# Finer update schedule for the last thirty-odd edge groups, an early path for the next-to-last node block, and reordered PSUM accumulation, counts and zero fills in the GNN kernel

A Trainium2 kernel in Tile, reviewed for correctness before it was run.

## The reference

~~~python
import numpy as np
import jax
import jax.numpy as jnp
def _softmax(x, axis=-1):
    return jax.nn.softmax(x, axis=axis)
def _gelu(x):
    return jax.nn.gelu(x, approximate=True)
def _silu(x):
    return jax.nn.silu(x)
def _sigmoid(x):
    return jax.nn.sigmoid(x)
def _layernorm(x, axis=-1, eps=1e-05):
    m = jnp.mean(x, axis=axis, keepdims=True)
    v = jnp.var(x, axis=axis, keepdims=True)
    return (x - m) / jnp.sqrt(v + eps)
def _scatter_add(tgt, idx, src, axis=0):
    return tgt.at[idx].add(src)
def _segment_sum(src, seg, n):
    return jax.ops.segment_sum(src, seg, n)
kernel_name = 'mk_gnn_resnorm_d1_gnn_r8_f4eb6c'
def setup_inputs(seed: int=0):
    np.random.seed(seed)
    _w = jnp.asarray
    def _rec_inputs():
        import jax
        import jax.numpy as jnp
        _gk = jax.random.key(seed)
        x = -0.0005121 + 1.001 * jax.random.normal(jax.random.fold_in(_gk, 1), (12500, 64), jnp.float32)
        src = jax.random.randint(jax.random.fold_in(_gk, 2), (200000,), 0, 12500, jnp.int32)
        dst = jnp.minimum((12500 * jax.random.uniform(jax.random.fold_in(_gk, 3), (200000,)) ** 2.0).astype(jnp.int32), 99999)
        _o = jnp.argsort(dst, stable=True)
        src = src[_o]
        dst = dst[_o]
        edge_attr_32 = 0.000216709 + 1.00012 * jax.random.normal(jax.random.fold_in(_gk, 12), (200000, 32), jnp.float32)
        return (x, src, dst, edge_attr_32)
    x, src, dst, edge_attr_32 = _rec_inputs()
    def _L0_gnn_setup():
        import jax, jax.numpy as jnp
        import numpy as np
        N_NODES = 6250
        N_EDGES = 100000
        D_NODE = 64
        D_EDGE = 32
        D_HID = 128
        def _mlp(x, W1, b1, W2, b2):
            return jax.nn.relu(x @ W1 + b1) @ W2 + b2
        key = jax.random.key(seed)
        ks = jax.random.split(key, 12)
        inp = {'nodes': jax.random.normal(ks[0], (N_NODES, D_NODE), dtype=jnp.float32), 'row': jax.random.randint(ks[1], (N_EDGES,), 0, N_NODES, dtype=jnp.int32), 'col': jax.random.randint(ks[2], (N_EDGES,), 0, N_NODES, dtype=jnp.int32), 'edge_features': jax.random.normal(ks[3], (N_EDGES, D_EDGE), dtype=jnp.float32)}
        d_in_msg = 2 * D_NODE + D_EDGE
        inp['mW1'] = jax.random.normal(ks[4], (d_in_msg, D_HID), dtype=jnp.float32) / np.sqrt(d_in_msg)
        inp['mb1'] = jnp.zeros((D_HID,), dtype=jnp.float32)
        inp['mW2'] = jax.random.normal(ks[5], (D_HID, D_NODE), dtype=jnp.float32) / np.sqrt(D_HID)
        inp['mb2'] = jnp.zeros((D_NODE,), dtype=jnp.float32)
        d_in_upd = 2 * D_NODE
        inp['uW1'] = jax.random.normal(ks[6], (d_in_upd, D_HID), dtype=jnp.float32) / np.sqrt(d_in_upd)
        inp['ub1'] = jnp.zeros((D_HID,), dtype=jnp.float32)
        inp['uW2'] = jax.random.normal(ks[7], (D_HID, D_NODE), dtype=jnp.float32) / np.sqrt(D_HID)
        inp['ub2'] = jnp.zeros((D_NODE,), dtype=jnp.float32)
        return inp
    _L0_gnn_all = _L0_gnn_setup()
    _L0_gnn_in = {k: v for k, v in _L0_gnn_all.items() if k in ('mW1', 'mb1', 'mW2', 'mb2', 'uW1', 'ub1', 'uW2', 'ub2')}
    del _L0_gnn_all
    return {'x': x, 'src': src, 'dst': dst, 'edge_attr_32': edge_attr_32, 'L0_gnn_mW1': _L0_gnn_in['mW1'], 'L0_gnn_mb1': _L0_gnn_in['mb1'], 'L0_gnn_mW2': _L0_gnn_in['mW2'], 'L0_gnn_mb2': _L0_gnn_in['mb2'], 'L0_gnn_uW1': _L0_gnn_in['uW1'], 'L0_gnn_ub1': _L0_gnn_in['ub1'], 'L0_gnn_uW2': _L0_gnn_in['uW2'], 'L0_gnn_ub2': _L0_gnn_in['ub2']}
def reference(x, src, dst, edge_attr_32, L0_gnn_mW1, L0_gnn_mb1, L0_gnn_mW2, L0_gnn_mb2, L0_gnn_uW1, L0_gnn_ub1, L0_gnn_uW2, L0_gnn_ub2):
    import jax
    import jax.numpy as jnp
    def _L0_gnn_ref(nodes, row, col, edge_features, mW1, mb1, mW2, mb2, uW1, ub1, uW2, ub2):
        import jax, jax.numpy as jnp
        import numpy as np
        N_NODES = 6250
        N_EDGES = 100000
        D_NODE = 64
        D_EDGE = 32
        D_HID = 128
        def _mlp(x, W1, b1, W2, b2):
            return jax.nn.relu(x @ W1 + b1) @ W2 + b2
        msg_in = jnp.concatenate([nodes[row], nodes[col], edge_features], axis=-1)
        messages = _mlp(msg_in, mW1, mb1, mW2, mb2)
        aggregated = jax.ops.segment_sum(messages, col, num_segments=nodes.shape[0])
        upd_in = jnp.concatenate([nodes, aggregated], axis=-1)
        return _mlp(upd_in, uW1, ub1, uW2, ub2)
    x = _layernorm(x + _L0_gnn_ref(x, src, dst, edge_attr_32, L0_gnn_mW1, L0_gnn_mb1, L0_gnn_mW2, L0_gnn_mb2, L0_gnn_uW1, L0_gnn_ub1, L0_gnn_uW2, L0_gnn_ub2), axis=-1)
    return x
_drawn_inputs = setup_inputs
def setup_inputs(seed=0):
    import zlib
    import numpy as np
    out = dict(_drawn_inputs(seed))
    spreads = {'L0_gnn_mb1': (0.0, 0.1),
     'L0_gnn_mb2': (0.0, 0.1),
     'L0_gnn_ub1': (0.0, 0.311),
     'L0_gnn_ub2': (0.0, 0.1)}
    factors = {}
    for name, (base, spread) in spreads.items():
        noise = np.random.default_rng([zlib.crc32(name.encode()), seed]).standard_normal(out[name].shape)
        drawn = base * np.exp(spread * noise) if base else spread * noise
        out[name] = jnp.asarray(drawn.astype(out[name].dtype))
    for name, factor in factors.items():
        out[name] = (out[name] * factor).astype(out[name].dtype)
    return out
~~~

## The kernel before

This version passed the check below.

Parts that the change does not touch are left out, as marked.

~~~python
from contextlib import ExitStack
import numpy as np
import concourse.bass as bass
import concourse.tile as tile
from concourse import mybir
from concourse.masks import make_identity
from concourse._compat import with_exitstack
F32 = mybir.dt.float32
I32 = mybir.dt.int32
AF = mybir.ActivationFunctionType
ALU = mybir.AluOpType
AX = mybir.AxisListType
ET = mybir.EngineType
P = 128
N, D, DE, DH = 12500, 64, 32, 128
E = 200000
EPS = 1e-5
NB = -(-N // P)
NPAD = NB * P
NT = -(-E // P)
SUB = 6
SUP = 12
NSUP = -(-NT // SUP)
NTP = NSUP * SUP
EPAD = NTP * P
NSUB = -(-NT // SUB)
WIN = 32
TPP = -(-NTP // P)
EBULK = TPP * P * P
PADDST = -100000
PADWIN = 1000000
EK, SK = (0, P - DE), (DE, DE + WIN)
ROWB = 9
XG = 10
NCH = 8
HB = NCH // 2
EARLY = NCH * P
GE = 26
BS = 11
UB = 4
NCOL = (-(-N // P) + UB) * P
UN = 448
UW = UN + WIN
ONE = D - 1
LS = 8
def shared(g):
    return next((n for n in (12, 6, 4, 3, 2) if n * 2 * N * P * (g + 1) <= (WIN - 8) * E * NSUP), 1)
def opener(t):
    return t - t % SUP % shared(t // SUP)
def listed(s):
    return sorted({opener(t) for t in range(s * SUB, (s + 1) * SUB)})
LISTS = [t for s in range(NSUP * SUP // SUB) for t in (listed(s) + [listed(s)[-1]] * LS)[:LS]]
XCOLS = NB * P
XBASE = 8320
U8 = mybir.dt.uint8
YBASE = XBASE + 4 * XCOLS
BEGIN, FINAL = 11, 255
RATES = 0.47, 0.42
SWING = 0.04
def progress(s, early=0.0):
    s = max(s + 1 - BEGIN, 0)
    return s * (RATES[0] + (RATES[1] - RATES[0]) * s / (2 * NSUB)) + (early if s else 0.0)
COPIED = []
for s in range(NSUB):
    while min(progress(s), progress(s, -SWING if s % 2 else SWING)) >= len(COPIED) + 1 and s + 3 < FINAL:
        COPIED.append(s + 3)
LAST = 4 * (N - 1)
ACTS, CHUNK = 68, 8
def updates():
    def node(s):
        return N * min(1.0, s * SUB * P / E) ** 2
    at = [0]
    for s in range(1, NSUB):
        if s > at[-1] and node(s + 1) - node(at[-1]) > UN - WIN:
            at.append(s)
    return at
UPD = updates()
UL = min(UB, -(-int(N * (1 - (UPD[-1] * SUB * P / E) ** 2) + WIN) // P)) * P
@with_exitstack
def gnn_kernel(ctx: ExitStack, tc: tile.TileContext, x1T, x, eT, e_rows, src, src_row, dst, dst_row, wlist, wrow, wnext, whalf,
               mW1, mb1, mW2, mb2, uW1, ub1, uW2, ub2, out):
    nc = tc.nc
    const = ctx.enter_context(tc.tile_pool(name="const", bufs=1))
    dram = ctx.enter_context(tc.tile_pool(name="dram", bufs=1, space=bass.MemoryType.DRAM))
    psum = ctx.enter_context(tc.tile_pool(name="psum", bufs=2, space=bass.MemoryType.PSUM))
    A = dram.tile([NPAD, DH], F32, name="tab_a")
    B = dram.tile([NPAD, DH], F32, name="tab_b")
    B0 = dram.tile([EARLY, DH], F32, name="tab_b0")
    BF = mybir.dt.bfloat16
    K = len(UPD)
    xtop = const.tile([P, XCOLS], F32, name="xtop")
    xbot = const.tile([P, XCOLS], F32, name="xbot")
    src_s = const.tile([P, NT], I32, name="src_s")
    wint = const.tile([1, len(LISTS)], I32, name="wint")
    past = const.tile([1, 1], F32, name="past")
    col_a = const.tile([P, 2, P, 2], I32, name="col_a")
    w1b = const.tile([P, DH], F32, name="w1b")
    b1 = const.tile([P, DH], F32, name="b1")
    sums_s = [const.tile([P, UW], F32, name=f"sums_s{k}") for k in range(2)]
    xw = [const.tile([P, UB * P], F32, name=f"xw{k}") for k in range(2)]
    hT = const.tile([DH, UB * P], F32, name="hTu")
    rhs = [const.tile([P, SUP // 2, DH], F32, name=f"rhs{k}") for k in range(2)]
    operand = [const.tile([P, SUP // 2, P], F32, name=f"l{k}") for k in range(3)]
    w1a = const.tile([P, DH], F32, name="w1a")
    w2 = const.tile([DH, D], F32, name="w2")
    b2c = const.tile([D, 1], F32, name="b2c")
    u1a = const.tile([D, DH], F32, name="u1a")
    uz = const.tile([P, DH], F32, name="uz")
    ub1_s = const.tile([DH, 1], F32, name="ub1_s")
    u2 = const.tile([DH, D], F32, name="u2")
    ux = const.tile([P, D], F32, name="ux")
    w2u = const.tile([DH, DH], F32, name="w2u")
    ident = const.tile([P, P], F32, name="ident")
    eps = const.tile([P, 1], F32, name="eps")
    ones = const.tile([P, 1], F32, name="ones")
    slot_i = const.tile([P, WIN], I32, name="slot_i")
    pidx_i = const.tile([P, 1], I32, name="pidx_i")
    pidx = const.tile([P, 1], F32, name="pidx")
    one = const.tile([P, 1], BF, name="one")
    zero_b = const.tile([P, UW], BF, name="zero_b")
    cpool = ctx.enter_context(tc.tile_pool(name="cpsum", bufs=1, space=bass.MemoryType.PSUM))
    cps = cpool.tile([P, WIN + SUP], F32, name="cps")
    slot = cps[:, :WIN]
    drc = const.tile([P, NT], F32, name="drc")
    flag_i = const.tile([1, 1], I32, name="flag_i")
    usup = const.tile([1, K], I32, name="usup")
    ustep = const.tile([1, K], I32, name="ustep")
    woff = const.tile([1, len(LISTS)], I32, name="woff")
    wh = const.tile([P, NTP // 2], I32, name="wh")
    wa = const.tile([SUP, NSUP], I32, name="wa")
    wb = const.tile([SUP, NSUP], I32, name="wb")
    rows = ctx.enter_context(tc.tile_pool(name="rows", bufs=ROWB))
    xg = {}
    def frees(s):
        a = (XG + 1) // 2 + s - XG - ROWB
        return min(2 * a + 1, XG - 1) if a < (XG + 1) // 2 else XG + a - (XG + 1) // 2
    def tiles(s):
        return range(s * SUB, min((s + 1) * SUB, NT))
    def gathered_tiles(s):
        return tiles(s)[:SUB - 2 * (s in COPIED)]
    def gather(s):
        if s >= XG or s % 2 == 0:
            buf = rows.tile([P, SUB, DH], F32, name="xg")
        else:
            buf = xg[s - 1][0]
        if s < XG:
            a = buf.rearrange("p k (b d) -> p (k b) d", d=D)[:, s % 2 * SUB:(s % 2 + 1) * SUB, :]
        else:
            a = buf.rearrange("p (b k) d -> p k b d", b=2)
        for i, t in enumerate(gathered_tiles(s)):
            nc.gpsimd.indirect_dma_start(
                out=a[:, i, :] if s < XG else a[:, i // 2, i % 2, :], out_offset=None, in_=A[:, :] if s >= XG else x[:, :],
                in_offset=bass.IndirectOffsetOnAxis(ap=src_s[:, t:t + 1], axis=0))
        xg[s] = buf, a
    with tc.tile_pool(name="sup", bufs=2) as sup, tc.tile_pool(name="work", bufs=2) as work, tc.manual_schedule():
        L, S, SB, xs, hs, pcs, sums = {}, {}, {}, {}, {}, {}, {}
        pt = psum.tile([P, SUB // 2, P], F32, name="pt", tag="sums")
        def loadd(g):
# ... lines 159 to 165 left out
        def select(g, at=None):
# ... lines 167 to 177 left out
            s = sup.tile([P, SUP, WIN], F32, name="sel")
# ... lines 179 to 207 left out
        def transpose(s):
            a = xg.pop(s)[1]
            xt = work.tile([P, SUB // 2, P], F32, name="xt", bufs=1)
# ... lines 211 to 214 left out
        def columns_list():
            cols = work.tile([P, 2, 2, P], I32, name="cols", tag="tb")
# ... lines 217 to 224 left out
        def portion(s, total, early=(0.0, 0.0)):
            found = []
            for j, c in enumerate(COPIED):
                lo, hi = (min(max(int((progress(s + d, early[d + 1]) - j) * total / 2 + 1e-6) * 2, 0), total) for d in (-1, 0))
                if lo < hi:
                    if c not in xc:
                        xc[c] = work.tile([P, P], F32, name="xc")
# ... lines 232 to 254 left out
        def quota(s):
            if s not in quotas:
                early = [-SWING if (s + d) % 2 else SWING for d in (-1, 0)]
                quotas[s] = [(o, c, ACTS + e) for o, c, lo, hi in portion(s, P - ACTS, early) for e in range(lo, hi, 2)]
            return quotas[s]
        def fetch(todo, n):
            ready = []
            while todo and n:
                o, c, a = todo[0]
                m = min(len([t for t in todo if t[1] == c]), n // 2)
                del todo[:m]
                n -= 2 * m
                ready += [(o, *x) for x in addresses(c, a, a + 2 * m, ET.DVE)]
            return ready
        def join(ready):
            for o, e, top, bot in ready:
# ... lines 271 to 274 left out
        def parts(n):
            if n == SUB:
                return [(slice(0, 2), SUB // 2)]
            return [(slice(b, b + 1), (n - b + 1) // 2) for b in range(2) if n > b]
        def edge_part(s):
            n = len(tiles(s))
            g, j = divmod(s, SUP // SUB)
            pc = psum.tile([P, 2, 4, DH], F32, name="pc")[:, :, :SUB // 2]
            for i in range(n):
                k, b = divmod(i, 2)
                q, m = 64 * b, j * SUB // 2 + k
                w = m if shared(g) == 1 else (j * SUB + i) // shared(g)
                copied = s in COPIED and i >= SUB - 2
                nc.tensor.matmul(pc[:, b, k, :], L[g][q:q + 64, m, :], rhs[g % 2][q:q + 64, w, :],
                                 start=s >= XG or k == 0, stop=s >= XG and not copied)
                if copied:
                    nc.tensor.matmul(pc[:, b, k, :], xc[s][q:q + 64], w1a[q:q + 64], start=False, stop=True)
            pcs[s] = pc
        def node_part(s):
            n = len(tiles(s))
            pc = pcs.pop(s)
            h = work.tile([P, 2, SUB // 2, DH], F32, name="h")
            if s < XG:
                xt = xs.pop(s)
                for i in range(n):
                    k, b = divmod(i, 2)
                    q = 64 * b
                    nc.tensor.matmul(pc[:, b, k, :], xt[q:q + 64, k, :], w1a[q:q + 64], start=False,
                                     stop=i + 2 >= n)
                nc.scalar.activation(h, pc, AF.Relu)
            else:
                a = xg.pop(s)[0].rearrange("p (b k) f -> p b k f", b=2)
                m = SUB // 2 - (s in COPIED)
                todo = quota(s)
                if n == SUB:
                    nc.vector.tensor_tensor(pc[:, :, :m], pc[:, :, :m], a[:, :, :m], op=ALU.add)
                    ready = fetch(todo, CHUNK - 2 * (s in COPIED))
                    nc.vector.tensor_scalar(h, pc, 0.0, None, op0=ALU.max)
                else:
                    for b, m in parts(n):
                        nc.vector.tensor_tensor(pc[:, b, :m], pc[:, b, :m], a[:, b, :m], op=ALU.add)
                        nc.vector.tensor_scalar(h[:, b, :m], pc[:, b, :m], 0.0, None, op0=ALU.max)
                    ready = []
                join(ready + fetch(todo, CHUNK))
            hs[s] = h
        def opened(u):
            ps = psum.tile([DH, UW], F32, name="sums")
            pn = psum.tile([1, UW], F32, name="cnt", bufs=1)
            nc.tensor.matmul(ps, zero_b[:, :P], zero_b, start=True, stop=False)
            sums[u] = ps, pn
        def collect(s):
            n = len(tiles(s))
            g, j = divmod(s, SUP // SUB)
            k0 = j * SUB
            u = period[s]
            ends = s == NSUB - 1 or period[s + 1] != u
            if s == 0 or period[s - 1] != u:
                opened(u)
            ps, pn = sums[u]
            h = hs.pop(s)
            at = [t for t in listed(s) if t < NT]
            _, ws = nc.values_load_multi_w_load_instructions(
                woff[0:1, s * LS:s * LS + len(at)], engines=[ET.PE], min_val=0, max_val=UW - WIN,
                skip_runtime_bounds_check_because="they are limited to this")
            ws = [ws[at.index(opener(t))] for t in tiles(s)]
            for i in range(n):
                nc.tensor.matmul(ps[:, bass.ds(ws[i], WIN)], h[:, i % 2, i // 2, :], S[g][:, k0 + i, :],
                                 start=False, stop=ends and i == n - 1)
            if s == 0 or period[s - 1] != u:
                nc.tensor.matmul(pn, zero_b[:, 0:1], zero_b, start=True, stop=False)
            for i in range(n):
                nc.tensor.matmul(pn[:, bass.ds(ws[i], WIN)], one, SB[g][:, k0 + i, :, 1], start=False,
                                 stop=ends and i == n - 1)
        def carry(u):
            d = nc.values_load(ustep[0:1, u:u + 1], engines=[ET.PE], min_val=0, max_val=UW - WIN,
                               skip_runtime_bounds_check_because="they are limited to this")
            ps, pn = sums[u]
            nc.tensor.matmul(ps[:, :WIN], ident, sums_s[(u - 1) % 2][:, bass.ds(d, WIN)], start=False, stop=False)
            nc.tensor.matmul(pn[:, :WIN], ident[:, 0:1], xw[(u - 1) % 2][:, bass.ds(d, WIN)], start=False, stop=False)
        def close(u):
            ps, pn = sums.pop(u)
            nc.scalar.copy(sums_s[u % 2], ps)
            nc.scalar.copy(xw[u % 2][0:1, :UW], pn)
        us = {}
        def width(u):
            return UN if u + 1 < K else UL
        def blocks(u):
            return UB if u + 1 < K else UL // P
        def columns(u):
            n0 = nc.values_load(usup[0:1, u:u + 1], engines=[ET.SP], min_val=0, max_val=N - 1,
                                skip_runtime_bounds_check_because="destinations are node numbers")
            nc.sync.dma_start(xw[u % 2][ONE:, :width(u)], x1T[:, bass.ds(n0, width(u))])
            us[u] = n0
        def update(u):
            n = width(u)
            pu = psum.tile([DH, UN], F32, name="pu", tag="pc")[:, :n]
            nc.tensor.matmul(pu, w2u, sums_s[u % 2][:, :n], start=True, stop=False)
            nc.tensor.matmul(pu, uz, xw[u % 2][:, :n], start=False, stop=True)
            pus[u] = pu
        def activated(u):
            nc.scalar.activation(hT[:, :width(u)], pus.pop(u), AF.Relu, bias=ub1_s)
        pus = {}
        def residual(u):
            py = psum.tile([P, UB, D], F32, name="py", tag="pc")
            for i in range(blocks(u)):
                nc.tensor.matmul(py[:, i], xw[u % 2][:, i * P:(i + 1) * P], ux, start=True, stop=False)
                nc.tensor.matmul(py[:, i], hT[:, i * P:(i + 1) * P], u2, start=False, stop=True)
            ys[u] = py
        def evacuate(u):
            y = work.tile([P, UB, D], F32, name="y")
            nc.scalar.copy(y, ys[u])
            ys[u] = y
        def statistics(u):
            st = work.tile([P, UB, nc.vector.BN_STATS_DIM], F32, name="st")
            mv = work.tile([P, UB, nc.vector.BN_AGGR_DIM], F32, name="mv")
            for i in range(blocks(u)):
                nc.vector.bn_stats(out=st[:, i], in_=ys[u][:, i])
            for i in range(blocks(u)):
                nc.vector.bn_aggr(out=mv[:, i], in_=st[:, i])
            mvs[u] = mv
        def deviation(u):
            sd = work.tile([P, UB], F32, name="sd")
            nc.scalar.activation(sd[:, :blocks(u)], mvs[u][:, :blocks(u), 1], AF.Sqrt, bias=eps)
            sds[u] = sd
        def norm(u):
            y, mv, sd = ys.pop(u), mvs.pop(u), sds.pop(u)
            rs = work.tile([P, UB], F32, name="rs")
            nc.vector.reciprocal(rs[:, :blocks(u)], sd[:, :blocks(u)])
            o = work.tile([P, UB, D], F32, name="y") if u + 1 == K else y
            for i in range(blocks(u)):
                nc.vector.tensor_scalar(o[:, i], y[:, i], mv[:, i, 0:1], rs[:, i:i + 1],
                                        op0=ALU.subtract, op1=ALU.mult)
            us[u] = (us[u], o)
        ys, mvs, sds = {}, {}, {}
        def store(u):
            n0, o = us.pop(u)
            nc.sync.dma_start(out[bass.ds(n0, blocks(u) * P), :].rearrange("(c p) d -> p c d", p=P), o[:, :blocks(u)])
        WCH = 1024
        def relative(a, b):
            wbc = work.tile([P, WCH], I32, name="wbc", tag="tb")
            nc.sync.dma_start(dst_s[:, a:b], dst[:, a:b])
            nc.sync.dma_start(wbc[:, :b - a], wrow[:, a:b].broadcast_to([P, b - a]))
            nc.vector.tensor_tensor(drc[:, a:b], dst_s[:, a:b], wbc[:, :b - a], op=ALU.subtract)
        def halves(a, b):
            for h in range(2):
                nc.sync.dma_start(wh[64 * h:64 * h + 64, a:b], whalf[h:h + 1, a:b].broadcast_to([64, b - a]))
        Av, Bv, B0v = (t.rearrange("(c p) f -> p c f", p=P) for t in (A, B, B0))
        full = NB // NCH * NCH * P
        xfull, yfull = (v[:, :full].rearrange("d (c i n) -> d c i n", i=NCH, n=P) for v in (xtop, xbot))
        xchunks = x1T[1:, :full].rearrange("d (c i n) -> d c i n", i=NCH, n=P)
        def spread(c):
            n = min(NCH, NB - c)
            return [(h, min(HB, n - HB * h)) for h in range(2) if n > HB * h]
        def columns_of(h, a, b, queue):
            m = min(b, NB // NCH)
            if m > a:
                queue.dma_start((yfull if h else xfull)[64 * h:64 * h + 64, a:m, HB * h:HB * h + HB],
                                xchunks[:, a:m, HB * h:HB * h + HB])
            if b > m and not h:
                queue.dma_start(xtop[:D, m * NCH * P:], x1T[1:, m * NCH * P:XCOLS])
        def others(a, b):
            nc.sync.dma_start(xfull[:D, a:b, HB:], xchunks[:, a:b, HB:])
            nc.sync.dma_start(yfull[D:, a:b, :HB], xchunks[:, a:b, :HB])
            if b == NB // NCH:
                nc.sync.dma_start(xbot[D:, full:], x1T[1:, full:XCOLS])
        def zeros(i, n):
            w = XCOLS // n
            nc.vector.memset(xtop[D:, i * w:(i + 1) * w], 0.0)
            nc.vector.memset(xbot[:D, i * w:(i + 1) * w], 0.0)
        def products(c, w):
            pb = psum.tile([P, 2, HB, DH], F32, name="pb", tag="pc")
            for i in range(HB):
                for h, m in spread(c):
                    if i < m:
                        nc.tensor.matmul(pb[:, h, i, :], (xbot if h else xtop)[64 * h:64 * h + 64, (c + HB * h + i) * P:(c + HB * h + i + 1) * P],
                                         w[64 * h:64 * h + 64], start=True, stop=True)
            return pb, work.tile([P, 2, HB, DH], F32, name="tb")
        def chunk_a(c):
            pb, tb = products(c, w1a)
            for h, m in spread(c):
                if h:
                    nc.vector.tensor_copy(tb[:, h, :m], pb[:, h, :m])
                else:
                    nc.scalar.copy(tb[:, h, :m], pb[:, h, :m])
            n = min(NCH, NB - c)
            nc.scalar.dma_start(Av[:, c:c + n, :], tb.rearrange("p h i f -> p (h i) f")[:, :n])
        def chunk_b(c, into):
            pb, tb = products(c, w1b)
            n = min(NCH, NB - c)
            pf, tf = (t.rearrange("p h i f -> p (h i) f")[:, :n] for t in (pb, tb))
            nc.vector.tensor_tensor(tf, pf, b1.unsqueeze(1).broadcast_to([P, n, DH]), op=ALU.add)
            for v in into:
                nc.sync.dma_start(v[:, c:c + n, :], tf)
        def offsets():
# ... lines 469 to 472 left out
            while k < K:
                end = UPD[k + 1:] + [NSUB]
                d = end[0] - UPD[k]
                n = 1
                while k + n < K and k and end[n] - UPD[k + n] == d:
                    n += 1
                if k:
                    nc.vector.tensor_copy(usup[:, k:k + n], wv[:, UPD[k]:UPD[k] + (n - 1) * d + 1:d, 0])
                w, o = (v[:, UPD[k]:UPD[k] + n * d].rearrange("o (n d) t -> o n (d t)", n=n) for v in (wv, ov))
                nc.vector.tensor_tensor(o, w, usup[:, k:k + n].unsqueeze(2).broadcast_to([1, n, d * LS]),
                                        op=ALU.subtract)
                k += n
            nc.vector.tensor_tensor(ustep[:, 1:], usup[:, 1:], usup[:, :-1], op=ALU.subtract)
            for v in (woff[:, :NSUB * LS], ustep[:, 1:]):
                nc.vector.tensor_scalar(v, v, 0.0, float(UW - WIN), op0=ALU.max, op1=ALU.min)
        dst_s = drc.bitcast(I32)
        nc.scalar.dma_start(src_s[:, :64], src[:, :64])
# ... lines 490 to 494 left out
        nc.scalar.dma_start(src_s[:, 64:], src[:, 64:])
        make_identity(nc, ident)
        nc.gpsimd.iota(slot_i, pattern=[[1, WIN]], base=0, channel_multiplier=0)
        nc.gpsimd.iota(pidx_i, pattern=[[0, 1]], base=-SK[0], channel_multiplier=1)
        nc.gpsimd.iota(pidx_i[64:], pattern=[[0, 1]], base=64 - SK[1], channel_multiplier=1)
# ... lines 500 to 504 left out
        nc.vector.memset(zero_b, 0.0)
        for t in (*xw, hT):
            nc.vector.memset(t, 0.0)
        nc.sync.dma_start(b1, mb1.rearrange("(o f) -> o f", o=1).broadcast_to([P, DH]))
        for h in range(2):
            nc.sync.dma_start(w1b[64 * h:64 * h + D], mW1[D:2 * D, :])
# ... lines 511 to 514 left out
        for r in rhs:
            for o in EK:
                nc.sync.dma_start(r[o:o + DE], mW1[2 * D:, :].unsqueeze(1).broadcast_to([DE, SUP // 2, DH]))
        for k, c in enumerate(range(0, NB, NCH)):
            chunk_a(c)
            if k == 0:
                chunk_b(0, [B0v, Bv])
            if k == 2:
                w0 = wint[:, :GE * SUP // SUB * LS]
                nc.vector.tensor_scalar(past, w0[:, GE * SUP // SUB * LS - 1:], float(EARLY - WIN), None, op0=ALU.is_gt)
                nc.vector.tensor_scalar(w0, w0, float(EARLY - WIN), None, op0=ALU.min)
                windows(0)
# ... lines 527 to 535 left out
        def rest(s):
            if 3 <= s < 9 and s % 2:
                others((s - 3) // 2 * 4, (s - 3) // 2 * 4 + 4)
            if 3 <= s < 11:
# ... lines 540 to 547 left out
            elif s == BS:
# ... lines 549 to 552 left out
                nc.scalar.dma_start(b2c, mb2.rearrange("(f o) -> f o", o=1))
                nc.vector.memset(uz[:D], 0.0)
                nc.vector.memset(ux[:D], 0.0)
                nc.vector.memset(eps, EPS)
                nc.vector.memset(ones, 1.0)
                nc.vector.tensor_copy(ux[D:], ident[D:, D:])
                nc.scalar.dma_start(uz[D:], uW1[0:D, :])
                nc.scalar.dma_start(ux[ONE:ONE + 1], ub2.rearrange("(o f) -> o f", o=1))
                nc.scalar.dma_start(ub1_s, ub1.rearrange("(f o) -> f o", o=1))
                nc.scalar.dma_start(u2, uW2)
            elif s == BS + 2:
                weights()
                checks()
        def weights():
            pw = psum.tile([D, DH], F32, name="pw", tag="pc")
            nc.tensor.transpose(pw, w2, ident)
            w2T = work.tile([D, DH], F32, name="w2T", bufs=1)
            nc.vector.tensor_copy(w2T, pw)
            pw2 = psum.tile([DH, DH], F32, name="pw2", tag="pc")
            nc.tensor.matmul(pw2, w2T, u1a, start=True, stop=True)
            nc.vector.tensor_copy(w2u, pw2)
            pw3 = psum.tile([1, DH], F32, name="pw3", tag="pc")
            nc.tensor.matmul(pw3, b2c, u1a, start=True, stop=True)
            nc.vector.tensor_copy(uz[0:1, :], pw3)
        def checks():
            mm = work.tile([P, 4], F32, name="mm", bufs=1)
            r = E - (NT - 1) * P
            nc.vector.tensor_reduce(mm[:, 0:1], drc, AX.X, ALU.max)
            nc.vector.tensor_reduce(mm[:, 1:2], drc[:, :NT - 1], AX.X, ALU.min)
            nc.vector.tensor_tensor(mm[:r, 1:2], mm[:r, 1:2], drc[:r, NT - 1:], op=ALU.min)
            back = work.tile([SUP, NSUP], F32, name="back", bufs=1)
            nc.vector.tensor_tensor(back, wb, wa, op=ALU.is_lt)
            nc.vector.memset(mm[:, 2:3], 0.0)
            nc.vector.tensor_reduce(mm[:SUP, 2:3], back, AX.X, ALU.add)
            nc.vector.tensor_scalar(mm[:, 0:1], mm[:, 0:1], float(WIN - 1), None, op0=ALU.is_gt)
            nc.vector.tensor_scalar(mm[:, 1:2], mm[:, 1:2], 0.0, None, op0=ALU.is_lt)
            nc.vector.tensor_reduce(mm[:, 3:4], mm[:, 0:3], AX.X, ALU.add)
            pf = psum.tile([1, 1], F32, name="pf", tag="pc")
            nc.tensor.matmul(pf, mm[:, 3:4], ones, start=True, stop=True)
            uf = work.tile([1, K + 1], F32, name="uf", bufs=1)
            nc.vector.tensor_copy(uf[:, :K], usup)
            nc.vector.memset(uf[:, K:], float(N))
            gap = work.tile([1, K + 1], F32, name="gap", bufs=1)
            nc.vector.tensor_tensor(gap[:, :K], uf[:, 1:], uf[:, :-1], op=ALU.subtract)
            nc.vector.tensor_scalar(gap[:, :K - 1], gap[:, :K - 1], float(UN), None, op0=ALU.is_gt)
            nc.vector.tensor_scalar(gap[:, K - 1:K], gap[:, K - 1:K], float(min(UN, UL)), None, op0=ALU.is_gt)
            nc.vector.tensor_copy(gap[:, K:], past)
            bad = work.tile([1, 1], F32, name="bad", bufs=1)
            nc.vector.tensor_reduce(bad, gap, AX.X, ALU.add)
            nc.vector.tensor_tensor(flag_i, pf, bad, op=ALU.add)
        due = {(UPD[u + 1] if u + 1 < K else NSUB) + 1: u for u in range(K)}
        last = NSUB + 1
        period = [max(u for u in range(K) if UPD[u] <= s) for s in range(NSUB)]
        transpose(0)
        edge_part(0)
        gathered = XG
        chunks = list(range(NCH, NB, NCH))
        for s in range(last + 2):
            g, j = divmod(s, SUP // SUB)
            while gathered < NSUB and frees(gathered) < s:
                gather(gathered)
                gathered += 1
            tail = due.get(s - 1) == K - 1
            def earlier(n):
                return next((u for d, u in due.items() if u + 1 < K and s - d == n - (u + 2 == K and n > 2)), None)
            if tail:
                norm(K - 1)
            if s + 2 < NSUB:
                windows(s + 2)
            if s < NSUB:
                node_part(s)
            for stage, n in ((evacuate, 2), (statistics, 3), (deviation, 4), (norm, 5)):
                if earlier(n) is not None:
                    stage(earlier(n))
            if 1 <= s <= NSUB:
                collect(s - 1)
            if s + 1 in due:
                close(due[s + 1])
            if j == 0 and g + 1 < NSUP:
                select(g + 1, s)
                load(g + 1)
                counts(g + 1)
            if j == 1 and g + 2 < NSUP:
                loadd(g + 2)
            if chunks and s >= BS and chunks[0] < NCH + NB * (s + 1 - BS) / (SUP // SUB * (GE - 1) - BS):
                chunk_b(chunks.pop(0), [Bv])
            if s in due and due[s] + 1 < K:
                carry(due[s] + 1)
            if s in due:
                update(due[s])
            if s + 1 < NSUB:
                if s + 1 < XG:
                    transpose(s + 1)
                edge_part(s + 1)
            if earlier(1) is not None:
                residual(earlier(1))
            if due.get(s) == K - 1:
                activated(K - 1)
                residual(K - 1)
                statistics(K - 1)
                deviation(K - 1)
            if s + 2 in due:
                columns(due[s + 2])
            rest(s)
            while s < NSUB and quota(s):
                join(fetch(quota(s), CHUNK))
            singly(s, 0, 1)
            if s in due and due[s] + 1 < K:
                activated(due[s])
            if tail:
                store(K - 1)
            if earlier(5) is not None:
                store(earlier(5))
    flag = nc.values_load(flag_i[0:1, 0:1], min_val=0, max_val=2 * EBULK,
                          skip_runtime_bounds_check_because="a count of edges")
    with tc.If(flag > 0), tc.tile_pool(name="gen", bufs=1) as up:
        b2 = up.tile([P, D], F32, name="b2")
        nc.sync.dma_start(b2, mb2.rearrange("(o f) -> o f", o=1).broadcast_to([P, D]))
        ub2_s = up.tile([P, D], F32, name="ub2_s")
        nc.sync.dma_start(ub2_s, ub2.rearrange("(o f) -> o f", o=1).broadcast_to([P, D]))
        u1 = up.tile([P, DH], F32, name="u1")
        nc.sync.dma_start(u1[:D], uW1[D:2 * D, :])
        nc.sync.dma_start(u1[D:], uW1[0:D, :])
        agg = dram.tile([NPAD + P, D], F32, name="agg")
        ZCH = 11
        zero = up.tile([P, ZCH * D], F32, name="zero")
# ... lines 679 to 681 left out
        wab = up.tile([P, DH], F32, name="wab")
        nc.sync.dma_start(wab, mW1[:2 * D, :])
        we = up.tile([DE, DH], F32, name="we")
        nc.sync.dma_start(we, mW1[2 * D:, :])
        down_i = up.tile([P, P], I32, name="down_i")
        nc.gpsimd.iota(down_i, pattern=[[-1, P]], base=P, channel_multiplier=0)
        down = up.tile([P, P], F32, name="down")
        nc.vector.tensor_copy(down, down_i)
        part_i = up.tile([P, 1], I32, name="part_i")
        nc.gpsimd.iota(part_i, pattern=[[0, 1]], base=NPAD, channel_multiplier=1)
        spare = up.tile([P, 1], F32, name="spare")
        nc.vector.tensor_copy(spare, part_i)
        first = up.tile([P, 1], F32, name="first")
        nc.vector.tensor_scalar(first, spare, -1.0, float(NPAD + P), op0=ALU.mult, op1=ALU.add)
        with tc.For_i(0, NT, 1) as t:
            ix = up.tile([P, 2], I32, name="ix")
            nc.sync.dma_start(ix[:, 0:1], src[:, bass.ds(t, 1)])
            nc.sync.dma_start(ix[:, 1:2], dst[:, bass.ds(t, 1)])
            di = up.tile([P, P], I32, name="di")
            nc.sync.dma_start(di, dst_row[:, bass.ds(t * P, P)].broadcast_to([P, P]))
            er = up.tile([P, DE], F32, name="er")
            nc.sync.dma_start(er, e_rows[bass.ds(t * P, P), :])
            real = up.tile([P, 1], F32, name="real")
            nc.vector.tensor_scalar(real, ix[:, 1:2], 0.0, None, op0=ALU.is_ge)
            safe = up.tile([P, 1], F32, name="safe")
            nc.vector.tensor_scalar(safe, ix[:, 1:2], 0.0, None, op0=ALU.max)
            di2 = up.tile([P, 1], I32, name="di2")
            nc.vector.tensor_copy(di2, safe)
            rows = up.tile([P, 2, D], F32, name="rows")
            for k, i in ((0, ix[:, 0:1]), (1, di2[:, 0:1])):
                nc.gpsimd.indirect_dma_start(out=rows[:, k, :], out_offset=None, in_=x[:, :],
                                             in_offset=bass.IndirectOffsetOnAxis(ap=i, axis=0))
            px = psum.tile([P, P], F32, name="px", tag="sums")
            nc.tensor.transpose(px, rows.rearrange("p k d -> p (k d)"), ident)
            xx = up.tile([P, P], F32, name="xx")
            nc.vector.tensor_copy(xx, px)
            pe = psum.tile([DE, P], F32, name="pe", tag="sums")
            nc.tensor.transpose(pe, er, ident)
            ee = up.tile([DE, P], F32, name="ee")
            nc.vector.tensor_copy(ee, pe)
            pc = psum.tile([P, DH], F32, name="pcg", tag="pc")
            nc.tensor.matmul(pc, xx, wab, start=True, stop=False)
            nc.tensor.matmul(pc, ee, we, start=False, stop=True)
            hb = up.tile([P, DH], F32, name="hb")
            nc.vector.tensor_tensor(hb, pc, b1, op=ALU.add)
            h = up.tile([P, DH], F32, name="hg")
            nc.scalar.activation(h, hb, AF.Relu)
            sel = up.tile([P, P], F32, name="selg")
            nc.vector.tensor_tensor(sel, di, ix[:, 1:2].broadcast_to([P, P]), op=ALU.is_equal)
            wd = up.tile([P, P], F32, name="wd")
            nc.vector.tensor_tensor(wd, sel, down, op=ALU.mult)
            m = up.tile([P, 1], F32, name="m")
            nc.vector.tensor_reduce(m, wd, AX.X, ALU.max)
            lead = up.tile([P, 1], F32, name="lead")
            nc.vector.tensor_tensor(lead, m, first, op=ALU.is_equal)
            nc.vector.tensor_tensor(lead, lead, real, op=ALU.mult)
            row = up.tile([P, 1], F32, name="row")
            nc.vector.tensor_tensor(row, safe, spare, op=ALU.subtract)
            nc.vector.tensor_tensor(row, row, lead, op=ALU.mult)
            io = up.tile([P, 1], I32, name="io")
            nc.vector.tensor_tensor(io, row, spare, op=ALU.add)
            ph = psum.tile([P, P], F32, name="phg", tag="cnt", bufs=1)
            nc.tensor.matmul(ph, h, sel, start=True, stop=True)
            mT = up.tile([P, P], F32, name="mT")
            nc.scalar.copy(mT, ph)
            po = psum.tile([P, D], F32, name="po", tag="sums")
            nc.tensor.matmul(po, sel, b2, start=True, stop=False)
            nc.tensor.matmul(po, mT, w2, start=False, stop=True)
            msg = up.tile([P, D], F32, name="msg")
# ... lines 751 to 754 left out
        with tc.For_i(0, NB, 1) as c:
            ax = up.tile([P, 2, D], F32, name="ax")
            nc.sync.dma_start(ax[:, 0, :], agg[bass.ds(c * P, P), :])
            nc.sync.dma_start(ax[:, 1, :], x[bass.ds(c * P, P), :])
            pa = psum.tile([P, P], F32, name="pa", tag="sums")
            nc.tensor.transpose(pa, ax.rearrange("p k d -> p (k d)"), ident)
            aT = up.tile([P, P], F32, name="aT")
            nc.vector.tensor_copy(aT, pa)
            ph = psum.tile([DH, P], F32, name="phu", tag="pc")
            nc.tensor.matmul(ph, u1, aT, start=True, stop=True)
            hT = up.tile([DH, P], F32, name="hT")
            nc.scalar.activation(hT, ph, AF.Relu, bias=ub1_s)
            pu = psum.tile([P, D], F32, name="pug", tag="sums")
            nc.tensor.matmul(pu, hT, u2, start=True, stop=True)
            y = up.tile([P, D], F32, name="y")
            nc.vector.tensor_tensor(y, ax[:, 1], pu, op=ALU.add)
            nc.vector.tensor_tensor(y, y, ub2_s, op=ALU.add)
            st = up.tile([P, nc.vector.BN_STATS_DIM], F32, name="st")
            nc.vector.bn_stats(out=st, in_=y)
            mv = up.tile([P, nc.vector.BN_AGGR_DIM], F32, name="mv")
            nc.vector.bn_aggr(out=mv, in_=st)
            sd = up.tile([P, 1], F32, name="sd")
            nc.scalar.activation(sd, mv[:, 1:2], AF.Sqrt, bias=eps)
            rs = up.tile([P, 1], F32, name="rs")
            nc.vector.reciprocal(rs, sd)
            o = up.tile([P, D], F32, name="o")
            nc.vector.tensor_scalar(o, y, mv[:, 0:1], rs, op0=ALU.subtract, op1=ALU.mult)
            nc.sync.dma_start(out[bass.ds(c * P, P), :], o)
def kernel(x, src, dst, edge_attr_32, L0_gnn_mW1, L0_gnn_mb1, L0_gnn_mW2, L0_gnn_mb2,
# ... lines 784 to 817 left out
    args = [nc.dram_tensor(k, v.shape, mybir.dt.from_np(v.dtype), kind="ExternalInput").ap()
            for k, v in arrays.items()]
    args.append(nc.dram_tensor("out_0", (NCOL, D), F32, kind="ExternalOutput").ap())
# ... lines 821 to 825 left out
~~~

## The change

The change shortens the kernel's tail. The last periods are cut into steps of at most four edge groups, so the final node block is only 192 columns wide, and the next-to-last block is collected, closed, updated and stored in two steps instead of going through the five-step pipeline. Count matmuls and copies now run before the wide ones, and the `uz` and `ux` products go first, so less work waits on the last hidden sums. The zero fill of `xtop` and `xbot` moves from VectorE to ScalarE.

~~~diff
--- before.py
+++ after.py
@@ -72,11 +72,13 @@
     at = [0]
     for s in range(1, NSUB):
         if s > at[-1] and node(s + 1) - node(at[-1]) > UN - WIN:
             at.append(s)
-    return at
+    at = [a for a in at if a < NSUB - 32]
+    steps = -(-(NSUB - 2 - at[-1]) // 4)
+    return at + [at[-1] + -(-(NSUB - 2 - at[-1]) * (i + 1) // steps) for i in range(steps)]
 UPD = updates()
-UL = min(UB, -(-int(N * (1 - (UPD[-1] * SUB * P / E) ** 2) + WIN) // P)) * P
+UL = min(UB * P, -(-int(N * (1 - (UPD[-1] * SUB * P / E) ** 2) + WIN) // 64) * 64)
 @with_exitstack
 def gnn_kernel(ctx: ExitStack, tc: tile.TileContext, x1T, x, eT, e_rows, src, src_row, dst, dst_row, wlist, wrow, wnext, whalf,
                mW1, mb1, mW2, mb2, uW1, ub1, uW2, ub2, out):
     nc = tc.nc
@@ -336,50 +338,51 @@
             _, ws = nc.values_load_multi_w_load_instructions(
                 woff[0:1, s * LS:s * LS + len(at)], engines=[ET.PE], min_val=0, max_val=UW - WIN,
                 skip_runtime_bounds_check_because="they are limited to this")
             ws = [ws[at.index(opener(t))] for t in tiles(s)]
-            for i in range(n):
-                nc.tensor.matmul(ps[:, bass.ds(ws[i], WIN)], h[:, i % 2, i // 2, :], S[g][:, k0 + i, :],
-                                 start=False, stop=ends and i == n - 1)
             if s == 0 or period[s - 1] != u:
                 nc.tensor.matmul(pn, zero_b[:, 0:1], zero_b, start=True, stop=False)
             for i in range(n):
                 nc.tensor.matmul(pn[:, bass.ds(ws[i], WIN)], one, SB[g][:, k0 + i, :, 1], start=False,
                                  stop=ends and i == n - 1)
+            for i in range(n):
+                nc.tensor.matmul(ps[:, bass.ds(ws[i], WIN)], h[:, i % 2, i // 2, :], S[g][:, k0 + i, :],
+                                 start=False, stop=ends and i == n - 1)
         def carry(u):
             d = nc.values_load(ustep[0:1, u:u + 1], engines=[ET.PE], min_val=0, max_val=UW - WIN,
                                skip_runtime_bounds_check_because="they are limited to this")
             ps, pn = sums[u]
             nc.tensor.matmul(ps[:, :WIN], ident, sums_s[(u - 1) % 2][:, bass.ds(d, WIN)], start=False, stop=False)
             nc.tensor.matmul(pn[:, :WIN], ident[:, 0:1], xw[(u - 1) % 2][:, bass.ds(d, WIN)], start=False, stop=False)
         def close(u):
             ps, pn = sums.pop(u)
+            nc.scalar.copy(xw[u % 2][0:1, :UW], pn)
             nc.scalar.copy(sums_s[u % 2], ps)
-            nc.scalar.copy(xw[u % 2][0:1, :UW], pn)
         us = {}
         def width(u):
             return UN if u + 1 < K else UL
         def blocks(u):
-            return UB if u + 1 < K else UL // P
+            return UB if u + 1 < K else -(-UL // P)
         def columns(u):
             n0 = nc.values_load(usup[0:1, u:u + 1], engines=[ET.SP], min_val=0, max_val=N - 1,
                                 skip_runtime_bounds_check_because="destinations are node numbers")
             nc.sync.dma_start(xw[u % 2][ONE:, :width(u)], x1T[:, bass.ds(n0, width(u))])
             us[u] = n0
         def update(u):
             n = width(u)
             pu = psum.tile([DH, UN], F32, name="pu", tag="pc")[:, :n]
-            nc.tensor.matmul(pu, w2u, sums_s[u % 2][:, :n], start=True, stop=False)
-            nc.tensor.matmul(pu, uz, xw[u % 2][:, :n], start=False, stop=True)
+            nc.tensor.matmul(pu, uz, xw[u % 2][:, :n], start=True, stop=False)
+            nc.tensor.matmul(pu, w2u, sums_s[u % 2][:, :n], start=False, stop=True)
             pus[u] = pu
         def activated(u):
             nc.scalar.activation(hT[:, :width(u)], pus.pop(u), AF.Relu, bias=ub1_s)
         pus = {}
         def residual(u):
-            py = psum.tile([P, UB, D], F32, name="py", tag="pc")
+            py = psum.tile([P, UB, D], F32, name="py", tag="sums" if u + 2 == K else "pc")
             for i in range(blocks(u)):
-                nc.tensor.matmul(py[:, i], xw[u % 2][:, i * P:(i + 1) * P], ux, start=True, stop=False)
-                nc.tensor.matmul(py[:, i], hT[:, i * P:(i + 1) * P], u2, start=False, stop=True)
+                nc.tensor.matmul(py[:, i], xw[u % 2][:, i * P:(i + 1) * P], ux, start=i == 0, stop=False)
+            for i in range(blocks(u)):
+                nc.tensor.matmul(py[:, i], hT[:, i * P:(i + 1) * P], u2, start=False, stop=i + 1 == blocks(u))
             ys[u] = py
         def evacuate(u):
             y = work.tile([P, UB, D], F32, name="y")
             nc.scalar.copy(y, ys[u])
@@ -438,10 +441,10 @@
             if b == NB // NCH:
                 nc.sync.dma_start(xbot[D:, full:], x1T[1:, full:XCOLS])
         def zeros(i, n):
             w = XCOLS // n
-            nc.vector.memset(xtop[D:, i * w:(i + 1) * w], 0.0)
-            nc.vector.memset(xbot[:D, i * w:(i + 1) * w], 0.0)
+            for t in (xtop[D:], xbot[:D]):
+                nc.scalar.activation(t[:, i * w:(i + 1) * w], ident[:D, 0:1].broadcast_to([D, w]), AF.Copy, scale=0.0)
         def products(c, w):
             pb = psum.tile([P, 2, HB, DH], F32, name="pb", tag="pc")
             for i in range(HB):
                 for h, m in spread(c):
@@ -613,21 +616,28 @@
                 gather(gathered)
                 gathered += 1
             tail = due.get(s - 1) == K - 1
             def earlier(n):
-                return next((u for d, u in due.items() if u + 1 < K and s - d == n - (u + 2 == K and n > 2)), None)
+                return next((u for d, u in due.items() if u + 2 < K and s - d == n), None)
             if tail:
                 norm(K - 1)
             if s + 2 < NSUB:
                 windows(s + 2)
+            if s == UPD[K - 1]:
+                collect(s - 1)
+                for stage in (close, update, activated, residual, evacuate):
+                    stage(K - 2)
+            if s == UPD[K - 1] + 1:
+                for stage in (statistics, deviation, norm, store):
+                    stage(K - 2)
             if s < NSUB:
                 node_part(s)
             for stage, n in ((evacuate, 2), (statistics, 3), (deviation, 4), (norm, 5)):
                 if earlier(n) is not None:
                     stage(earlier(n))
-            if 1 <= s <= NSUB:
+            if 1 <= s <= NSUB and s != UPD[K - 1]:
                 collect(s - 1)
-            if s + 1 in due:
+            if s + 1 in due and s != UPD[K - 1]:
                 close(due[s + 1])
             if j == 0 and g + 1 < NSUP:
                 select(g + 1, s)
                 load(g + 1)
@@ -637,9 +647,9 @@
             if chunks and s >= BS and chunks[0] < NCH + NB * (s + 1 - BS) / (SUP // SUB * (GE - 1) - BS):
                 chunk_b(chunks.pop(0), [Bv])
             if s in due and due[s] + 1 < K:
                 carry(due[s] + 1)
-            if s in due:
+            if s in due and due[s] + 2 != K:
                 update(due[s])
             if s + 1 < NSUB:
                 if s + 1 < XG:
                     transpose(s + 1)
@@ -656,9 +666,9 @@
             rest(s)
             while s < NSUB and quota(s):
                 join(fetch(quota(s), CHUNK))
             singly(s, 0, 1)
-            if s in due and due[s] + 1 < K:
+            if s in due and due[s] + 2 < K:
                 activated(due[s])
             if tail:
                 store(K - 1)
             if earlier(5) is not None:
~~~

## The check

The check is the build for the chip, then a run in the instruction-level simulator with its race detector on. The run must end, and the outputs must be finite and agree with the reference within bounds. The ways it can end:

A. it passes
B. a data race: two accesses to the same memory (SBUF, PSUM or DRAM) that nothing orders, a PSUM bank conflict among them
C. a semaphore race: a wait that different increments can meet, or an increment or clear that is not ordered with a wait and can change what the wait sees
D. deadlock or hang: instructions wait on each other for ever, whether the build finds the cycle, the simulator stops, or the run times out
E. NaN or inf turns up in an output or on the way
F. wrong values: finite, but they differ from the reference by more than the check allows
G. a read of memory that was never written or still holds another tile's data, or an access out of bounds
H. the build refuses the kernel: no space, an operand or instruction that the hardware rules do not allow, or a check of the builder such as low-precision accumulation
I. the chip stops the program with an error

## The review, before the run

Constants first. `NSUB` = 261. The filtered list ends at 225, so `steps` = 9 and `UPD` ends 225, 229, 233, 237, 241, 244, 248, 252, 256, 259, with K = 34. The last `due` entries are 257 for u=31, 260 for u=32 and 262 for u=33. `UL` = 192, so the last block has 2 pieces.

**Order of the stores to `out` (least trust).**
- `store(u)` writes `blocks(u) * P` = 512 rows from `n0`, although neighbouring bases are only about 270 to 415 rows apart. Each store's surplus rows are wrong and rely on the next block's store coming later.
- Block 32 now runs `for stage in (statistics, deviation, norm, store)` at s = `UPD[K - 1] + 1` = 260.
- Block 31 still obeys `s - d == n`: residual at 258, evacuate at 259, statistics at 260, deviation at 261, norm and store at 262. So `store(31)` is issued after `store(32)`.
- With node(s) ≈ 0.18432·s², base 31 ≈ 11705, base 32 ≈ 12080 and base 33 ≈ 12364. `store(31)` covers about 11705 to 12217 and overwrites some 137 rows that `store(32)` had finished.
- Columns 375 to 447 of block 31 hold nodes whose edges lie in period 32, so their aggregate is missing or partial. Columns 448 to 511 come from zeroed `xw` and `hT`, so their normalised rows are 0.
- `store(33)` starts near 12364 and repairs none of this. Both stores go through `nc.sync` to the same tensor and Tile orders them in code order, so this is a deterministic wrong overwrite, not a race.
- The fallback would rewrite everything only if `flag > 0`. The final gap is about 136 ± 4 against a limit of 192, and the other gaps stay below 448, so it stays off.

**Slots of tag `pc` (2 buffers) at s = 259.**
- `update(32)` wants a slot while `pc(259)` waits for `node_part(259)` and `py(31)` waits for `evacuate(31)`. Both consumers come later in the code.
- `node_part(259)` is VectorE work that needs only `edge_part(259)`, the gathered rows and a free `h` slot (`h(257)`, consumed at 258). None of these depends on `update(32)`, so VectorE can free `pc(259)`.
- This closes if the manual schedule keeps order per engine. It is a deadlock at build if it keeps one total order.

**Checked and found safe.**
- `py(32)` under tag `sums`: `sums(31)` was closed at 256, so a slot is free; `sums(33)` opens at 260 after `close(32)`.
- `collect(258)` runs once: the later call is guarded by `s != UPD[K - 1]`. `close(32)` and `update(32)` are guarded likewise.
- `carry(33)` at 260 reads `sums_s[0]` and row 0 of `xw[0]`, both written by `close(32)`.
- `hT`: `residual(31)` reads it at 258, before `activated(32)` at 259.
- `xw`: `columns(32)` at 258 follows `residual(30)` at 254; `columns(33)` at 260 follows `residual(31)` at 258.
- `residual` accumulation: one `start` for the bank, then first writes with `start=False`. By the Trainium skill's page "PSUM — Partial Sum Buffer", the start clears the bank's bits and a later matmul overwrites where the bit is clear. `edge_part` already used this form for s < `XG`.
- The swaps in `collect`, `close` and `update` keep each accumulation group's start and stop correct.
- `zeros` reads finite `ident`, made earlier, times 0.0.
- Last block: hT and xw columns 192 to 255 are stale but finite, and their rows lie past N. 12499 + 256 is below `NCOL` = 13056.
- `offsets` groups equal steps correctly for the new `UPD`.
- Tiles `y`, `st`, `mv`: at most two are live.

About 1.1 % of the rows end with errors of order one on normalised outputs, far beyond rounding.

Chances: A 6, B 3, C 1, D 20, E 1, F 64, G 2, H 3, I 0.
Forecast: F.

## The result

The version gave wrong values.

~~~text
output 0 (12500, 64): relative error 1.017e-01 (under 2e-2 is asked for); farthest at (12102, 7): -3.4501395225524902 for 0.8418101072311401
~~~

## The repair

A later version passed the same check. Against the failing version:

~~~diff
--- before.py
+++ after.py
@@ -611,24 +611,26 @@
         gathered = XG
         chunks = list(range(NCH, NB, NCH))
         for s in range(last + 2):
             g, j = divmod(s, SUP // SUB)
             while gathered < NSUB and frees(gathered) < s:
                 gather(gathered)
                 gathered += 1
             tail = due.get(s - 1) == K - 1
             def earlier(n):
-                return next((u for d, u in due.items() if u + 2 < K and s - d == n), None)
+                return next((u for d, u in due.items() if u + 2 < K and s - d == n and (n < 2 or u + 3 < K)), None)
             if tail:
                 norm(K - 1)
             if s + 2 < NSUB:
                 windows(s + 2)
             if s == UPD[K - 1]:
+                for stage in (evacuate, statistics, deviation, norm, store):
+                    stage(K - 3)
                 collect(s - 1)
                 for stage in (close, update, activated, residual, evacuate):
                     stage(K - 2)
             if s == UPD[K - 1] + 1:
                 for stage in (statistics, deviation, norm, store):
                     stage(K - 2)
             if s < NSUB:
                 node_part(s)
             for stage, n in ((evacuate, 2), (statistics, 3), (deviation, 4), (norm, 5)):
~~~

## Which parts matter

Each of these was run through the same check:

- only the part of the repair at lines 620 to 620 (from `return next((u for d, u in due.items() if u + 2 < K and s - d == n), N`) of the failing version: produced NaN or inf ("output 0 (12500, 64): relative error nan (under 2e-2 is asked for); farthest at (11846, 0): nan for -1.4195386171340942; 14208 of 800000 elements are not finite")

## Why

**The fault.** Two output blocks are stored in the wrong order, and each store writes more rows than its block has finished.

`store(u)` writes `blocks(u) * P` rows from `n0`. That is 512 rows for every block but the last, while neighbouring bases in the tail are only a few hundred rows apart. The surplus rows are meant to be overwritten by the next block's store, so stores must go out in rising `u`.

**The steps.** `NSUB` is 261. `UPD` ends 248, 252, 256, 259 and K is 34.
- `due` holds 257 for block 31 and 260 for block 32.
- The line `return next((u for d, u in due.items() if u + 2 < K and s - d == n), None)` still covers block 31. Its residual is at 258 and its store at 257 + 5 = 262.
- Block 32 leaves that pipeline. `if s == UPD[K - 1] + 1:` runs `for stage in (statistics, deviation, norm, store):` on `K - 2` at step 260.
- So `store(31)` follows `store(32)`.

**The arithmetic.** With node(s) = 0.18432·s², the bases are near 11705, 12080 and 12364. `store(31)` reaches about row 12217, some 137 rows into block 32. The first 73 or so have x but lack edges collected in period 32. The last 64 come from zeroed columns of `xw` and `hT`. The last block's store begins near 12364 and repairs none of it.

The reported row 12102 lies in this stretch, and its value is finite and wrong. If the relative error is a root-of-squares ratio, 137 wholly wrong rows of 12500 give sqrt(137/12500) ≈ 0.105, beside the 1.017e-01 reported.

**The repair.** The new loop at `if s == UPD[K - 1]:` runs evacuate through store for `K - 3`, which is block 31, at step 259. The stores then go 30 at 258, 31 at 259, 32 at 260, 33 at 263. The added `(n < 2 or u + 3 < K)` keeps block 31's residual at 258 and takes its later stages out of the pipeline. This restores the order, so it is a cure.

Both parts are needed. With line 620 alone, block 31 is never stored, and the run gave 14208 non-finite elements. That is 222 rows of 64. Block 30's store, from near 11336, ends near 11848, and block 32's begins near 12080, so about 232 rows stay unwritten. The reported row 11846 fits. With the loop alone, the ordinary `evacuate` at step 259 would look up `ys[31]` after `norm` had popped it, and tracing should stop with a KeyError (not run).

These parts of the change are not the fault: the order of counts and sums, the start flags in `residual`, the `sums` tag, `UL` and the fill in `zeros` all stand unaltered in the passing version.

**Not settled.** The exact bases and the number of wrong rows in the failing run are not printed. If 11846 is the first unwritten row, block 32 begins at 12068.

## On a chip

It should do the same harm on a chip: the stores go out in that order by the code, and the later one leaves finite wrong rows with no error raised. This rests on the code, and on Tile ordering two writes that may overlap; no run on a chip is shown.

## The review in hindsight

The review was right in letter and cause. The deciding step was to put both blocks on one clock, 262 for `store(31)` and 260 for `store(32)`, and then to ask which rows the two stores share. The stretch it named, about 12080 to 12217, holds the reported row 12102. It also checked that the last block's store begins too late to help, and that the fallback stays off.

One flaw is a place left open. It gave deadlock 20 over the `pc` slots at step 259, with "This closes if the manual schedule keeps order per engine". The failing version ran to its end, so the slots did not block it. The later version moves `evacuate(31)` ahead of `update(32)`, so its pass says nothing on that point.

Its bases are estimates from the expected distribution, and it wrote them with "≈" or "about". The part run suggests block 32 may begin a dozen rows lower, which changes nothing in the argument.

## What to carry to other kernels

Where each store writes a fixed-size block whose surplus the next store must cover, the order of the stores is part of correctness. When a change sends one block down a shorter path, write out the step at which it and its neighbours on either side are stored, and check that the order still holds. When a block is taken out of a shared pipeline, check that every remaining stage is run for it elsewhere: the half repair removed the late store without adding another and left rows unwritten.
